# A change to a kernel

A Trainium2 kernel in raw Bass. Each change is traced through the code before it is run; then its result is given, and at the end why.

## The inputs

From the reference program:

~~~python
kernel_name = 'mk_xattn_ffn_d1_seqx_r2_0e7031'
~~~

The reference program's inputs, by name, type and shape:

~~~text
x: float32 [16, 256, 512]
ctx_1024: float32 [16, 256, 512]
L0_xattn_wq: float32 [512, 512]
L0_xattn_wk: float32 [512, 512]
L0_xattn_wv: float32 [512, 512]
L0_xattn_wo_w: float32 [512, 512]
L0_xattn_wo_b: float32 [512]
L0_ffn_W_in: float32 [512, 2048]
L0_ffn_b_in: float32 [2048]
L0_ffn_W_out: float32 [2048, 512]
L0_ffn_b_out: float32 [512]
~~~

## The kernel

This version passes the check below. Parts that the changes do not touch are left out, as marked.

~~~python
from contextlib import ExitStack
import numpy as np
import concourse.bass as bass
from concourse import mybir
ACT = mybir.ActivationFunctionType
ALU = mybir.AluOpType
AX_X = mybir.AxisListType.X
F32 = mybir.dt.float32
F32R = mybir.dt.float32r
BF16 = mybir.dt.bfloat16
F16 = mybir.dt.float16
I32 = mybir.dt.int32
ABSMAX = bass.bass_isa.ReduceOp.absmax
P = 128
NB, S, D = 16, 256, 512
H, DK = 16, 32
FF = 2048
TOK = NB * S
KC = D // P
NC4 = H // KC
WINDOW = 128
STACK = P // DK
MROW = 3 * DK
VW = DK + 1
GW = NC4 * VW
FC = FF // P
TT = 512
NT = TOK // TT
SUB = TT // P
KEPT = 2
SPILT = NT - KEPT
EPS = 1e-5
SCORE_SCALE = float(np.sqrt(DK))
CONSTS = 3
TABLES = 5
QMIN = 1e-8
MAGIC = 1.5 * 2.0 ** 23
NEG = float(np.finfo(np.float32).min)
RSQRT_SEED = float(0x5F3759DF)
LN_ST = 7
LN_SC = 14
# ... lines 42 to 55 left out
def build(nc, t):
# ... lines 57 to 59 left out
    x1_d = nc.dram_tensor("x1_scratch", [TOK, D], F32, kind="Internal").ap()
    x1_rows = x1_d.rearrange("(n s p) d -> n p s d", p=P, s=2)
    x1_tiles = x1_d.rearrange("(n u p) d -> n p u d", p=P, u=SUB)
    out_tiles = out_d.rearrange("(n u p) d -> n p u d", p=P, u=SUB)
    hid_d = nc.dram_tensor("hidden_scratch", [SPILT * FC, P, TT], F32, kind="Internal").ap()
    win_rows = t["winT"].rearrange("(j p) d -> j p d", p=P)
    wout_rows = t["wout"].rearrange("(j p) d -> j p d", p=P)
    with ExitStack() as ctx:
        def sem(name):
            return ctx.enter_context(nc.semaphore(name))
        def sb(name, shape, dt=F32, where=ctx):
            return where.enter_context(nc.sbuf_tensor(name, shape, dt))
# ... lines 72 to 79 left out
        tiny = sb("tiny", [P, 8])
        magic_c = sb("magic_c", [P, 1])
# ... lines 82 to 107 left out
        rt = sb("rt", [P, 2, 2, S], F32, pa)
        roped = sb("roped", [P, KC, S], F32, pa)
        w_raw = sb("w_raw", [P, D], F32, pa)
        w_q = sb("w_q", [P, D], BF16, pa)
        row_max = sb("row_max", [P, 2, H], F32, pa)
        neg_max = sb("neg_max", [P, 2, P], F32, pa)
        bn = sb("bn", [P, 2, 2, 6], F32, pa)
        mv = sb("mv", [P, 2, 2, 2], F32, pa)
        veps = sb("veps", [P, 2], F32, pa)
        rstd = sb("rstd", [P, 2], F32, pa)
        nt_t = sb("nt_t", [P, 2], F32, pa)
        nmr = sb("nmr", [P, 2], F32, pa)
        veps2 = sb("veps2", [P, 2 * NB], F32, pa)
        nt_t2 = sb("nt_t2", [P, 2 * NB], F32, pa)
        dmax = sb("dmax", [P, 2 * NB], F32, pa)
        w_s = sb("w_s", [P, 4], F32, pa)
        pa.close()
        pb = ExitStack()
        wout_int = sb("wout_int", [P, FC, D], BF16, pb)
        h_kept = sb("h_kept", [P, KEPT * FC, TT], F32, pb)
        xq = sb("xq", [P, 2, SUB, D], F32, pb)
        qT_hi = sb("qT_hi", [P, 2, KC, TT], BF16, pb)
        qT_lo = sb("qT_lo", [P, 2, KC, TT], BF16, pb)
        h_ring = sb("h_ring", [P, 4, TT], F32, pb)
        wo_raw = sb("wo_raw", [P, 2, D], F32, pb)
        b_out = sb("b_out", [P, D], F32, pb)
        hmax = sb("hmax", [P, NT * FC], F32, pb)
        x_a = sb("x_a", [P, 2 * NB], F32, pb)
        x_b = sb("x_b", [P, 2 * NB], F32, pb)
        g_scale = sb("g_scale", [P, FC], F32, pb)
        wout_amax = sb("wout_amax", [P, FC], F32, pb)
        wout_pow = sb("wout_pow", [P, FC], F32, pb)
        wout_man = sb("wout_man", [P, FC], F32, pb)
        wp_s = sb("wp_s", [P, 2, 4], F32, pb)
        h_int = sb("h_int", [P, 4, TT], F32, pb)
        g_hi = sb("g_hi", [P, 4, TT], F16, pb)
        g_lo = sb("g_lo", [P, 4, TT], F16, pb)
        o_out = sb("o_out", [P, 2, D], F32, pb)
        pb.close()
        bank = [ctx.enter_context(nc.psum_tensor(f"bank{i}", [P, 512], F32)) for i in range(8)]
        ring = bank[0:2]
# ... lines 149 to 161 left out
        v_mm, o_mm, v_done = sem("v_mm"), sem("o_mm"), sem("v_done")
        qk_mm = {n: sem(n + "_mm") for n in ("q", "k")}
        rope_step = {n: sem(f"rope_{n}_step") for n in ("q", "k")}
        hi_done = {n: sem(n + "_hi_done") for n in ("q", "k")}
# ... lines 166 to 174 left out
        passed = sem("passed")
        b_in_sem = [sem(f"xq_in{i}") for i in range(2)]
        wo_raw_in = [sem(f"wo_raw_in{i}") for i in range(2)]
        bset, bset_pool = sem("bset"), sem("bset_pool")
        z_done, z_round, qt_mm, qt_hi, qt_lo = (sem(n) for n in ("z_done", "z_round", "qt_mm", "qt_hi", "qt_lo"))
        h_mm, gelu_done, hmax_done = sem("h_mm"), sem("gelu_done"), sem("hmax_done")
        h_out = [sem(f"h_out{i}") for i in range(4)]
        wo_chain = sem("wo_chain")
        cset, cset_pool = sem("cset"), sem("cset_pool")
        h_in = [sem(f"h_in{i}") for i in range(4)]
        xc_in = [sem(f"xc_in{i}") for i in range(2)]
        xc_b = sem("xc_b")
        hint_done, g_done, ghi_done, glo_done, y_mm, y_done = (
            sem(n) for n in ("hint_done", "g_done", "ghi_done", "glo_done", "y_mm", "y_done"))
        y_out = [sem(f"y_out{i}") for i in range(2)]
        ROPE_OPS = 6
        WQ_OPS = 7
        WO_OPS = 8
        LN2_OPS = 5
        STAGED = 16 * (STACK - 1)
        SLOT = {"k": 0, "q": 1}
        ORDER = [NC4 * c + i for i in range(NC4) for c in range(KC)]
        def steps(e, step):
            step(0, 0, False, False, True, True)
            step(1, 1, False, True, True, True)
            with e.Fori(1, NB // 2 - 1) as i:
                step(2 * i, 0, True, True, True, True)
                step(2 * i + 1, 1, True, True, True, True)
            step(NB - 2, 0, True, True, True, False)
            step(NB - 1, 1, True, True, False, False)
        def wait(e, s, value):
            if isinstance(value, int) and value <= 0:
                return
            e.wait_ge(s, value)
        def chain(e, s, base, separate=False):
            n = [0]
            def link(ins):
                n[0] += 1
                ins.then_inc(s, 1)
                e.wait_ge(s, base + n[0])
                if separate:
                    apart(e)
            link.count = n
            return link
        def rsqrt_seed(dve, link, v, r):
            link(dve.tensor_scalar(r.bitcast(I32), v.bitcast(I32), 1, None, ALU.logical_shift_right))
            link(dve.tensor_scalar(r.bitcast(I32), r.bitcast(I32), -1.0, RSQRT_SEED, ALU.mult, ALU.add))
        def rsqrt(e, link, v, r, tmp):
            for _ in range(3):
                link(e.tensor_tensor(tmp, r, r, ALU.mult))
                link(e.tensor_tensor(tmp, tmp, v, ALU.mult))
                link(e.tensor_scalar(tmp, tmp, -0.5, 1.5, ALU.mult, ALU.add))
                link(e.tensor_tensor(r, r, tmp, ALU.mult))
        def apart(e):
            e.sem_inc(passed, 1)
# ... lines 230 to 236 left out
        def _(sp):
            def load_ctx(j):
                wait(sp, c_lo, 2 * j)
                sp.dma_start(ctx_raw[:], ctx_cols[:, :, bass.ds(j * S, S)]).then_inc(ctx_in, 16)
            def load_xln(j):
                wait(sp, xt_mm, 2 * j)
                sp.dma_start(x_ln[:], x_rows[bass.ds(j, 1)].rearrange("o p s d -> p (o s) d")).then_inc(xln_in, 16)
            def load_xres(j):
                wait(sp, x1_out, 16 * j)
                apart(sp)
                wait(sp, y2_done, 2 * j)
                sp.dma_start(x_res[:], x_rows[bass.ds(j, 1)].rearrange("o p s d -> p (o s) d")).then_inc(xres_in, 16)
            def store_x1(j):
                sp.wait_ge(res_done, 2 * j + 2)
                sp.dma_start(x1_rows[bass.ds(j, 1)].rearrange("o p s d -> p (o s) d"), x_res[:]).then_inc(x1_out, 16)
            def load_win(j):
                wait(sp, wq_chain, WQ_OPS * j)
                sp.dma_start(w_raw[:], win_rows[bass.ds(j, 1)].rearrange("o p d -> p (o d)")).then_inc(win_in, 16)
            def stage_group(n, j, i):
                rows = slice(DK * i, DK * (i + 1))
                if i == 0:
                    sp.wait_ge(lo_done[n], 2 * (j + 1))
                    apart(sp)
                wait(sp, stacked[n], NC4 * j + i)
                for r, part in enumerate({"k": (part_hi, part_lo, part_hi), "q": (part_hi, part_hi, part_lo)}[n]):
                    sp.dma_start(stage[DK * r:DK * (r + 1), SLOT[n]], part[n][rows].bitcast(F32)).then_inc(stage_in[n], 16)
            wsrc = {n: t[n].rearrange("(c p) e -> p c e", p=P) for n in ("wk", "wq", "wv", "wo")}
            load_xln(0)
            sp.dma_start(ident[:], t["c_ident"]).then_inc(ident_in, 16)
            load_ctx(0)
            for n in ("wk", "wq", "wv"):
                sp.dma_start(weight_stage[n], wsrc[n]).then_inc(w_in[n], 16)
            sp.dma_start(rope[:].rearrange("p a b s -> p a (b s)"), t["c_rope"]).then_inc(c_in, 16)
            sp.dma_start(mask[:], t["c_mask"]).then_inc(c_in, 16)
            sp.dma_start(sel[:], t["c_sel"]).then_inc(c_in, 16)
            sp.dma_start(wo_b[:], t["wo_b"]).then_inc(c_in, 16)
            sp.dma_start(b_in[:], t["b_in"]).then_inc(c_in, 16)
            load_xln(1)
            load_ctx(1)
            load_win(0)
            sp.wait_ge(w_lo_done, 2)
            sp.dma_start(weight_stage["wo"], wsrc["wo"]).then_inc(w_in["wo"], 16)
            sp.wait_ge(w_lo_done, 3)
            stage_group("k", 0, 0)
            stage_group("q", 0, 0)
# ... lines 282 to 285 left out
            stage_group("k", 0, 3)
            def step(b, has_o, has_proj, has_xt, has_next):
                stage_group("q", b, 2)
                if has_o:
                    load_xres(b - 1)
                stage_group("q", b, 3)
                if has_xt:
                    load_xln(b + 2)
                if has_proj:
                    stage_group("k", b + 1, 0)
                    stage_group("k", b + 1, 1)
                    stage_group("q", b + 1, 0)
                    stage_group("k", b + 1, 2)
                if has_next:
                    load_ctx(b + 3)
                if has_proj:
                    stage_group("q", b + 1, 1)
                    stage_group("k", b + 1, 3)
                    load_win(b + 1)
                if has_o:
                    store_x1(b - 1)
            step(0, False, True, True, True)
            step(1, True, True, True, True)
            with sp.Fori(1, NB // 2 - 2) as i:
                step(2 * i, True, True, True, True)
                step(2 * i + 1, True, True, True, True)
            for b in range(NB - 4, NB):
                step(b, True, b + 1 < NB, b + 2 < NB, b + 3 < NB)
            load_xres(NB - 1)
            store_x1(NB - 1)
            sp.wait_ge(x1_out, 16 * NB)
            sp.wait_ge(a_done, 4)
            sp.dma_start(b_out[:], t["b_out"]).then_inc(b_out_in, 16)
            def load_xq(n, par):
                wait(sp, qt_mm, n - 1)
                sp.dma_start(xq[:, par], x1_tiles[bass.ds(n, 1)].rearrange("o p u d -> p (o u) d")).then_inc(b_in_sem[par], 16)
            def load_wout(j, par):
                wait(sp, wo_chain, WO_OPS * (j - 1))
                sp.dma_start(wo_raw[:, par], wout_rows[bass.ds(j, 1)].rearrange("o p d -> p (o d)")).then_inc(wo_raw_in[par], 16)
            def store_hidden(n):
                for f in range(FC):
                    sp.wait_ge(gelu_done, FC * n + f + 1)
                    sp.dma_start(hid_d[bass.ds(FC * n + f, 1)].rearrange("o p t -> p (o t)"), h_ring[:, f % 4]).then_inc(h_out[f % 4], 16)
            def tile_b(n, par, spilt, more):
                load_wout(2 * n, 0)
                load_wout(2 * n + 1, 1)
                if spilt:
                    store_hidden(n)
                if more:
                    load_xq(n + 2, par)
            load_xq(0, 0)
            load_xq(1, 1)
            tile_b(0, 0, True, True)
            tile_b(1, 1, True, True)
            with sp.Fori(1, SPILT // 2) as i:
                tile_b(2 * i, 0, True, True)
                tile_b(2 * i + 1, 1, True, True)
            for n in range(SPILT, NT):
                tile_b(n, n % 2, False, n + 2 < NT)
            def load_xc(i, par, tile):
                wait(sp, qt_mm, NT)
                wait(sp, y_done, SUB * (i - 1))
                sp.dma_start(xq[:, par], x1_tiles[bass.ds(tile, 1)].rearrange("o p u d -> p (o u) d")).then_inc(xc_in[par], 16)
            def store_y(i, tile):
                for u in range(SUB):
                    sp.wait_ge(y_done, SUB * i + u + 1)
                    sp.dma_start(out_tiles[bass.ds(tile, 1), :, u].rearrange("o p d -> p (o d)"), o_out[:, u % 2]).then_inc(y_out[u % 2], 16)
            load_xc(0, 0, SPILT)
            load_xc(1, 1, SPILT + 1)
            for i in range(KEPT):
                store_y(i, SPILT + i)
                load_xc(i + 2, i % 2, SPILT + i + 2 if i + 2 < KEPT else i + 2 - KEPT)
            for i in range(SPILT):
                store_y(KEPT + i, i)
                if i + 2 < SPILT:
                    load_xc(KEPT + i + 2, i % 2, i + 2)
            for q in y_out:
                sp.wait_ge(q, 16 * NT * SUB // 2)
        @block.tensor
        def _(pe):
            def split3(out, lhs, rhs, first, last):
                (l_hi, l_lo), (r_hi, r_lo) = lhs, rhs
                pe.matmul(out, l_hi, r_hi, start=first, stop=False)
                pe.matmul(out, l_hi, r_lo, start=False, stop=False)
                return pe.matmul(out, l_lo, r_hi, start=False, stop=last)
            def x_transposes(j, s):
                if s == 0:
                    pe.wait_ge(ln1_norm, 2 * j + 2)
                    wait(pe, wt_done, j - 1)
                    wait(pe, rope_step["q"], ROPE_OPS * j)
                for c in range(KC):
                    mm = pe.transpose(q_bank[s][:, c * P:(c + 1) * P], x_ln[:, s, c * P:(c + 1) * P], ident[:])
                mm.then_inc(xt_mm, 1)
            def o_transposes(j, s):
                if s == 0:
                    pe.wait_ge(onorm, NC4 * (j + 1))
                for c in range(KC):
                    mm = pe.transpose(pv_bank[s][:, c * P:(c + 1) * P], o_n[:, s, c].rearrange("p i d -> p (i d)"), ident[:])
                mm.then_inc(ot_mm, 1)
# ... lines 385 to 393 left out
            def qk_tile(j, which, half):
# ... lines 395 to 405 left out
                for a in range(2):
                    e = slice((2 * half + a) * P, (2 * half + a + 1) * P)
                    for c in range(KC):
                        mm = split3(dst[:, a * S:(a + 1) * S], (w_hi[w][:, c, e], w_lo[w][:, c, e]),
                                    (src[0][:, c], src[1][:, c]), c == 0, c == KC - 1)
                mm.then_inc(qk_mm[which], 1)
            def o_products(j, has_proj):
                for s in range(2):
# ... lines 414 to 442 left out
            def max_transposes(b):
                pe.wait_ge(msplit, 2 * (b + 1))
                wait(pe, ot_lo, 2 * b)
                for qb in range(2):
                    mm = pe.transpose(pv_bank[1][:, qb * P:(qb + 1) * P], neg_max[:, qb], ident[:])
                mm.then_inc(mT_mm, 1)
# ... lines 449 to 498 left out
            LAG = 2
            def step(b, par, has_c, has_o, has_proj, has_xt):
                tiles = [[] for _ in range(H // 2)]
                if has_proj:
                    tiles[0] += [lambda: qk_tile(b + 1, "k", 0)]
                    tiles[1] += [lambda: qk_tile(b + 1, "k", 1)]
                    tiles[2] += [lambda: x_transposes(b + 1, 0), lambda: x_transposes(b + 1, 1)]
                if has_o:
                    tiles[2] += [lambda: o_transposes(b - 1, 0), lambda: o_transposes(b - 1, 1)]
                if has_proj:
                    tiles[3] += [lambda: qk_tile(b + 1, "q", 0)]
                    tiles[4] += [lambda: qk_tile(b + 1, "q", 1)]
                    tiles[5] += [lambda: v_tile(b + 1, 0)]
                    tiles[6] += [lambda: v_tile(b + 1, 1, range(2))]
                    tiles[7] += [lambda: v_tile(b + 1, 1, range(2, KC))]
                for n in range(H):
                    scores(b, n)
                    if n % 2:
                        for tile in tiles[n // 2]:
                            tile()
                heavy = o_products(b - 1, has_proj) if has_o else iter(())
                for _ in range(4):
                    next(heavy, None)
                max_transposes(b)
                for _ in range(2):
                    next(heavy, None)
                for n in range(H + LAG):
                    if n < H:
                        scores_t(b, n)
                    next(heavy, None)
                    if n >= LAG:
                        weighted(b, par, n - LAG)
                assert next(heavy, "none") == "none"
                w_transposes(b, has_proj)
# ... lines 533 to 540 left out
            def q_transposes(n, par):
                for u in range(SUB):
                    pe.wait_ge(z_round, SUB * n + u + 1)
                    if u == 0:
                        wait(pe, qt_lo, KC * n)
                        wait(pe, qt_hi, KC * n)
                    for c in range(KC):
                        mm = pe.transpose(bank[4 + c][:, u * P:(u + 1) * P], xq[:, par, u, c * P:(c + 1) * P], ident[:])
                mm.then_inc(qt_mm, 1)
            def hidden_chunk(n, par, f):
                if f == 0:
# ... lines 552 to 558 left out
                mm.then_inc(h_mm, 1)
            def tile_b(n, par, more):
                for f in range(FC):
                    hidden_chunk(n, par, f)
                    if f == 9 and more:
                        q_transposes(n + 1, 1 - par)
# ... lines 565 to 572 left out
            pe.wait_ge(wo_chain, WO_OPS * FC)
            pe.wait_ge(gelu_done, FC * NT)
            def tile_c(i, par):
                wait(pe, y_done, SUB * (i - 1))
                for f in range(FC):
                    pe.wait_ge(ghi_done, FC * i + f + 1)
                    pe.wait_ge(glo_done, FC * i + f + 1)
                    for u in range(SUB):
                        for part in (g_hi, g_lo):
                            mm = pe.matmul(bank[4 * par + u][:], part[:, f % 4, u * P:(u + 1) * P], wout_int[:, f],
                                           start=f == 0 and part is g_hi, stop=f == FC - 1 and part is g_lo)
                    mm.then_inc(y_mm, 1)
# ... lines 585 to 590 left out
        def _(act):
            def split_hi(which, j):
                act.wait_ge(rope_step[which], ROPE_OPS * (j + 1))
                wait(act, stage_in[which], STAGED * NC4 * j)
                act.copy(part_hi[which][:], roped[:]).then_inc(hi_done[which], 1)
            def ctx_hi(j):
                act.wait_ge(ctx_in, 16 * (j + 1))
                wait(act, v_mm, 2 * j)
                act.copy(cT_hi[:], ctx_raw[:]).then_inc(c_hi, 1)
            def norm1(j):
                act.wait_ge(ln1_chain, LN_SC * (j + 1))
                for s in range(2):
                    act.activation(x_ln[:, s], x_ln[:, s], ACT.Identity, bias=nmr[:, s:s + 1],
                                   scale=rstd[:, s:s + 1]).then_inc(ln1_norm, 1)
            def lead(src, s, done):
                act.copy(t_hi[:, :, s * P:(s + 1) * P], src[s][:].rearrange("p (c t) -> p c t", c=KC)).then_inc(done, 1)
            def xt_lead(j, s):
                act.wait_ge(xt_mm, 2 * j + s + 1)
                lead(q_bank, s, xt_hi)
            def ot_lead(j, s, has_q):
                act.wait_ge(ot_mm, 2 * j + s + 1)
                if s == 0 and has_q:
                    act.wait_ge(qk_mm["q"], 2 * (j + 3))
                lead(pv_bank, s, ot_hi)
            def v_copy(j, par, s):
                act.wait_ge(v_mm, 2 * j + s + 1)
                act.copy(v_sb[:, par, s, :, 0:DK], kv_bank[s][:].rearrange("p (h d) -> p h d", h=H)).then_inc(v_done, 1)
            def centre(j, s):
                if s == 0:
                    act.wait_ge(ln2_chain, LN2_OPS * (j + 1) - 1)
                    wait(act, dmax_done, 2 * j)
                act.activation(rt[:, s].rearrange("p c t -> p (c t)"), x_res[:, s], ACT.Identity, bias=mv[:, 1, s, 0:1], scale=-1.0).then_inc(y2_done, 1)
            def max_copy(b, i):
                act.wait_ge(mT_mm, b + 1)
                act.copy(q_st[MROW:P, i::NC4, :],
                         pv_bank[1][MROW:P, 0:S].rearrange("p (o t) -> p o t", o=1).to_broadcast([P - MROW, KC, S])).then_inc(mT_done, 1)
            def stack_q(j, i):
                act.wait_ge(stage_in["q"], STAGED * (NC4 * j + i + 1))
                wait(act, st_mm, H * (j - 1) + KC * (i + 1))
                act.copy(q_st[0:MROW, i::NC4, :], stage[0:MROW, SLOT["q"]]).then_inc(stacked["q"], 1)
            def softmax_exp(b, n):
                act.wait_ge(st_mm, H * b + n + 1)
                wait(act, pv_mm, H * b + n - 3)
                act.activation(probs[:, n % 4].rearrange("p k q -> p (k q)"), ring[n % 2][:], ACT.Exp,
                               scale=SCORE_SCALE).then_inc(exp_done, 1)
            act.wait_ge(xln_in, 16)
            norm1(0)
            ctx_hi(0)
            xt_lead(0, 0)
            xt_lead(0, 1)
            def weight_hi(n):
                act.wait_ge(w_in[n], 16)
                act.copy(w_hi[n][:], weight_stage[n]).then_inc(w_hi_done, 1)
            for n in ("wk", "wq", "wv"):
                weight_hi(n)
            split_hi("k", 0)
            split_hi("q", 0)
            weight_hi("wo")
            v_copy(0, 0, 0)
            v_copy(0, 0, 1)
            ctx_hi(1)
            stack_q(0, 0)
            stack_q(0, 1)
            def step(b, par, has_c, has_o, has_proj, has_xt):
                if has_proj:
                    norm1(b + 1)
                stack_q(b, 2)
                if has_c:
                    centre(b - 2, 0)
                    centre(b - 2, 1)
                if has_proj:
                    xt_lead(b + 1, 0)
                    xt_lead(b + 1, 1)
                stack_q(b, 3)
                if has_proj:
                    split_hi("k", b + 1)
                if has_o:
                    ot_lead(b - 1, 0, has_proj)
                    ot_lead(b - 1, 1, has_proj)
                if has_proj:
                    v_copy(b + 1, 1 - par, 0)
                    v_copy(b + 1, 1 - par, 1)
                max_copy(b, 0)
                for n in range(H):
                    softmax_exp(b, n)
                    if n in (1, 3, 5):
                        max_copy(b, (n + 1) // 2)
                    if n == 4 and has_proj:
                        split_hi("q", b + 1)
                    if n == 8 and has_xt:
                        ctx_hi(b + 2)
                    if n == 13 and has_proj:
                        stack_q(b + 1, 0)
                act.wait_ge(wt_mm, b + 1)
                act.copy(win_int[:, :, bass.ds(b * P, P)],
                         q_bank[0][:].bitcast(BF16)[:, 0:D].rearrange("p (c f) -> p c f", c=KC)).then_inc(wt_done, 1)
                if has_proj:
                    stack_q(b + 1, 1)
            steps(act, step)
            centre(NB - 2, 0)
            centre(NB - 2, 1)
            ot_lead(NB - 1, 0, False)
            ot_lead(NB - 1, 1, False)
            centre(NB - 1, 0)
            centre(NB - 1, 1)
# ... lines 696 to 699 left out
            def scale_tile(n, par):
                act.wait_ge(b_in_sem[par], 8 * n + (16 if par == 0 else 8))
                for u in range(SUB):
                    col = bass.ds(SUB * n + u, 1)
                    act.activation(xq[:, par, u], xq[:, par, u], ACT.Identity, bias=x_b[:, col],
                                   scale=x_a[:, col]).then_inc(z_done, 1)
            def lead(n, par):
                act.wait_ge(qt_mm, n + 1)
                for c in range(KC):
                    act.copy(qT_hi[:, par, c], bank[4 + c][:]).then_inc(qt_hi, 1)
            def tile_b(n, par, spilt, more):
                for f in range(FC):
                    act.wait_ge(h_mm, FC * n + f + 1)
                    if spilt:
                        if f < 4:
                            wait(act, h_out[f], 64 * n)
                            wait(act, hmax_done, FC * n + f - 3)
                        else:
                            act.wait_ge(h_out[f % 4], 64 * n + 16 * (f // 4))
                            act.wait_ge(hmax_done, FC * n + f - 3)
                        dst = h_ring[:, f % 4]
                    else:
                        dst = h_kept[:, (n - SPILT) * FC + f]
                    act.activation(dst, bank[f % 4][:], ACT.Gelu, bias=b_in[:, f:f + 1],
                                   scale=g_scale[:, f:f + 1]).then_inc(gelu_done, 1)
                    if f == 4 and more:
                        scale_tile(n + 1, 1 - par)
                    if f == 11 and more:
                        lead(n + 1, 1 - par)
            scale_tile(0, 0)
            lead(0, 0)
            tile_b(0, 0, True, True)
            tile_b(1, 1, True, True)
            with act.Fori(1, SPILT // 2) as i:
                tile_b(2 * i, 0, True, True)
                tile_b(2 * i + 1, 1, True, True)
            for n in range(SPILT, NT):
                tile_b(n, n % 2, False, n + 1 < NT)
            act.wait_ge(cset, 4)
            def load_hidden(n, f):
                act.dma_start(h_ring[:, f % 4], hid_d[bass.ds(FC * n + f, 1)].rearrange("o p t -> p (o t)")).then_inc(h_in[f % 4], 16)
            for q in h_out:
                act.wait_ge(q, 16 * SPILT * FC // 4)
            for f in range(4):
                load_hidden(0, f)
            def lead_c(i, f):
                act.wait_ge(g_done, FC * i + f + 1)
                if f >= 4:
                    act.wait_ge(y_mm, FC * i + f - 3)
                else:
                    wait(act, y_mm, FC * i + f - 3)
                act.copy(g_hi[:, f % 4], h_int[:, f % 4]).then_inc(ghi_done, 1)
            def tile_c(i, src, spilt, more):
                for f in range(FC + 1):
                    if f < FC:
                        if spilt:
                            act.wait_ge(h_in[f % 4], 64 * src + 16 * (f // 4) + 16)
                        wait(act, glo_done, FC * i + f - 3)
                        wait(act, ghi_done, FC * i + f - 3)
                        chunk = h_ring[:, f % 4] if spilt else h_kept[:, FC * src + f]
                        act.activation(h_int[:, f % 4], chunk, ACT.Identity, bias=magic_c[:], scale=tiny[:, 5:6]).then_inc(hint_done, 1)
                    if f >= 1:
                        lead_c(i, f - 1)
                        if spilt and (more or f - 1 + 4 < FC):
                            act.wait_ge(hint_done, FC * i + f)
                            n, g = (src, f + 3) if f + 3 < FC else (src + 1, f + 3 - FC)
                            load_hidden(n, g)
            for i in range(KEPT):
                tile_c(i, i, False, True)
            with act.Fori(0, SPILT - 1) as i:
                tile_c(KEPT + i, i, True, True)
            tile_c(NT - 1, SPILT - 1, True, False)
        @block.vector
        def _(dve):
            def moments(link, src, which):
                for s in range(2):
                    link(dve.bn_stats(bn[:, which, s], src[:, s]))
                for s in range(2):
                    apart(dve)
                    link(dve.bn_aggr(mv[:, which, s], bn[:, which, s]))
            def ln1_moments(j):
                dve.wait_ge(xln_in, 16 * (j + 1))
                wait(dve, ln1_chain, LN_SC * j)
                link = chain(dve, ln1_moment, LN_ST * j)
                moments(link, x_ln, 0)
                wait(dve, ln1_norm, 2 * j)
                apart(dve)
                link(dve.tensor_scalar(veps[:], mv[:, 0, :, 1], EPS, None, ALU.add))
                rsqrt_seed(dve, link, veps[:], rstd[:])
                assert link.count[0] == LN_ST
            def ln2_moments(j):
                dve.wait_ge(res_done, 2 * (j + 1))
                wait(dve, y2_done, 2 * j)
                link = chain(dve, ln2_chain, LN2_OPS * j)
                moments(link, x_res, 1)
                link(dve.tensor_copy(ln2_mv[:, bass.ds(2 * j, 2)], mv[:, 1]))
                assert link.count[0] == LN2_OPS
            def largest(j, s):
                dve.wait_ge(y2_done, 2 * j + s + 1)
                dve.tensor_reduce(dmax[:, bass.ds(2 * j + s, 1)], rt[:, s].rearrange("p c t -> p (c t)"), AX_X, ALU.max,
                                  apply_absolute_value=True).then_inc(dmax_done, 1)
            def residual(j, s):
                dve.wait_ge(o_mm, 2 * j + s + 1)
                if s == 0:
                    dve.wait_ge(xres_b, 2 * (j + 1))
                dve.tensor_tensor(x_res[:, s], kv_bank[s][:], x_res[:, s], ALU.add).then_inc(res_done, 1)
            def row_maxima(b, n):
                h = ORDER[n]
                dve.wait_ge(s_mm, H * b + n + 1)
                apart(dve)
                for qb in range(2):
                    sc = ring[n % 2][:, qb * S:(qb + 1) * S]
                    dve.tensor_tensor_reduce(sc, sc, mask[:, qb], 1.0, NEG, ALU.add, ALU.max,
                                             row_max[:, qb, h:h + 1]).then_inc(max_done, 1)
            def split_max(b):
                dve.wait_ge(max_done, 2 * H * (b + 1))
                dve.tensor_scalar(neg_max[:, :, MROW:MROW + H].bitcast(F32R), row_max[:], -1.0, None, ALU.mult).then_inc(msplit, 1)
                dve.wait_ge(msplit, 2 * b + 1)
                dve.scalar_tensor_tensor(out=neg_max[:, :, MROW + H:P].bitcast(F32R), in0=row_max[:], scalar=-1.0,
                                         in1=neg_max[:, :, MROW:MROW + H], op0=ALU.mult, op1=ALU.subtract).then_inc(msplit, 1)
            def stack_k(j, i):
                dve.wait_ge(stage_in["k"], STAGED * (NC4 * j + i + 1))
                wait(dve, st_mm, H * (j - 1) + KC * (i + 1))
                dve.tensor_copy(k_st[0:MROW, i::NC4, :], stage[0:MROW, SLOT["k"]]).then_inc(stacked["k"], 1)
            def rotate(j, which, half):
                base = ROPE_OPS * j + 3 * half
                a, b = (z[:].rearrange("p (c s) -> p c s", c=2) for z in (q_bank if which == "q" else kv_bank))
                cos, sin = rope[:, 0], rope[:, 1]
                s = rope_step[which]
                if half == 0:
                    dve.wait_ge(qk_mm[which], 2 * (j + 1))
                    if which == "k":
                        wait(dve, lo_done["q"], 2 * j)
                        wait(dve, dmax_done, 2 * (j - 2))
                    else:
                        dve.wait_ge(lo_done["k"], 2 * (j + 1))
                dve.tensor_tensor(rt[:, 0], a, (cos, sin)[half], ALU.mult).then_inc(s, 1)
                dve.tensor_tensor(rt[:, 1], b, (sin, cos)[half], ALU.mult).then_inc(s, 1)
                dve.wait_ge(s, base + 2)
                dve.tensor_tensor(roped[:, 2 * half:2 * half + 2], rt[:, 0], rt[:, 1],
                                  (ALU.subtract, ALU.add)[half]).then_inc(s, 1)
                dve.wait_ge(s, base + 3)
            def rest(src, s, lead, count, done):
                dve.wait_ge(lead, count)
                tok = slice(s * P, (s + 1) * P)
                dve.tensor_tensor(t_lo[:, :, tok], src[s][:].rearrange("p (c t) -> p c t", c=KC),
                                  t_hi[:, :, tok].bitcast(F32), ALU.subtract).then_inc(done, 1)
            def xt_rest(j, s):
                rest(q_bank, s, xt_hi, 2 * j + s + 1, xt_lo)
            def ot_rest(j, s):
                rest(pv_bank, s, ot_hi, 2 * j + s + 1, ot_lo)
            def normalise(b, i):
                src = pv_bank[i % 2][:, 0:2 * GW].rearrange("p (q c e) -> p q c e", q=2, c=KC)
                dve.wait_ge(pv_mm, H * b + KC * (i + 1))
                wait(dve, onorm, NC4 * b + i)
                dve.reciprocal(o_rec[:], src[:, :, :, DK:VW]).then_inc(rec_done, 1)
                dve.wait_ge(rec_done, NC4 * b + i + 1)
                dve.tensor_tensor(o_n[:, :, :, i], src[:, :, :, 0:DK], o_rec[:].to_broadcast([P, 2, KC, DK]), ALU.mult).then_inc(onorm, 1)
            def quantise_win(b):
                dve.wait_ge(win_in, 16 * (b + 1))
# ... lines 860 to 862 left out
                link(dve.reciprocal(w_s[:, 2:3], w_s[:, 1:2]))
                link(dve.tensor_scalar(w_s[:, 3:4], w_s[:, 2:3], 127.0, None, ALU.mult))
                link(dve.tensor_scalar(w_raw[:], w_raw[:], w_s[:, 3:4], MAGIC, ALU.mult, ALU.add))
                wait(dve, wt_mm, b)
                link(dve.tensor_scalar(w_q[:], w_raw[:], MAGIC, None, ALU.subtract))
                link(dve.tensor_copy(win_amax[:, bass.ds(b, 1)], w_s[:, 1:2]))
                assert link.count[0] == WQ_OPS
            ln1_moments(0)
            dve.memset(neg_max[:], 0.0).then_inc(const_done, 1)
            dve.memset(magic_c[:], MAGIC).then_inc(const_done, 1)
            dve.wait_ge(ident_in, 16)
            dve.tensor_copy(ident_b[:], ident[:]).then_inc(const_done, 1)
            dve.wait_ge(const_done, CONSTS)
            def weight_lo(i, n):
                dve.wait_ge(w_hi_done, i + 1)
                dve.tensor_tensor(w_lo[n][:], weight_stage[n], w_hi[n][:].bitcast(F32), ALU.subtract).then_inc(w_lo_done, 1)
            xt_rest(0, 0)
            xt_rest(0, 1)
            for i, n in enumerate(("wk", "wq", "wv")):
                weight_lo(i, n)
            dve.wait_ge(w_lo_done, 1)
            dve.memset(v_sb[:, :, :, :, DK:VW], 1.0).then_inc(ones_done, 1)
            dve.wait_ge(c_in, 16 * TABLES)
            for which in ("k", "q"):
                rotate(0, which, 0)
                rotate(0, which, 1)
            weight_lo(3, "wo")
            ln1_moments(1)
            for i in range(NC4):
                stack_k(0, i)
            def step(b, par, has_c, has_o, has_proj, has_xt):
                between = {p: [] for p in range(H // 2)}
                if has_c:
                    between[0] += [lambda: ln2_moments(b - 2)]
                    between[3] += [lambda: largest(b - 2, 0), lambda: largest(b - 2, 1)]
                if has_proj:
                    between[2] += [lambda: xt_rest(b + 1, 0), lambda: xt_rest(b + 1, 1)]
                    between[3] += [lambda: rotate(b + 1, "k", 0)]
                    between[4] += [lambda: rotate(b + 1, "k", 1)]
                if has_o:
                    between[5] += [lambda: ot_rest(b - 1, 0), lambda: ot_rest(b - 1, 1)]
                for n in range(H):
                    row_maxima(b, n)
                    if n % 2:
                        for work in between[n // 2]:
                            work()
                split_max(b)
                if has_proj:
                    rotate(b + 1, "q", 0)
                    rotate(b + 1, "q", 1)
                    stack_k(b + 1, 0)
                quantise_win(b)
                normalise(b, 0)
                if has_xt:
                    ln1_moments(b + 2)
                if has_proj:
                    stack_k(b + 1, 1)
                if has_o:
                    residual(b - 1, 0)
                normalise(b, 1)
                if has_proj:
                    stack_k(b + 1, 2)
                normalise(b, 2)
                if has_o:
                    residual(b - 1, 1)
                normalise(b, 3)
                if has_proj:
                    stack_k(b + 1, 3)
# ... lines 931 to 950 left out
            dve.wait_ge(a_done, 4)
            dve.tensor_reduce(tiny[:, 0:1], ymax[:], AX_X, ALU.max).then_inc(bset, 1)
            dve.wait_ge(bset_pool, 1)
            link = chain(dve, bset, 1)
# ... lines 955 to 959 left out
            link(dve.tensor_scalar(tiny[:, 6:7], tiny[:, 2:3], 1.0 / 32767.0, 1.0 / 127.0, ALU.mult, ALU.mult))
            dve.tensor_scalar(g_scale[:], win_amax[:], tiny[:, 6:7], None, ALU.mult).then_inc(bset, 1)
            def round_tile(n, par):
                for u in range(SUB):
                    dve.wait_ge(z_done, SUB * n + u + 1)
                    dve.tensor_scalar(xq[:, par, u], xq[:, par, u], MAGIC, MAGIC, ALU.add, ALU.subtract).then_inc(z_round, 1)
            def rest(n, par):
                for c in range(KC):
                    dve.wait_ge(qt_hi, KC * n + c + 1)
                    dve.tensor_tensor(qT_lo[:, par, c], bank[4 + c][:], qT_hi[:, par, c], ALU.subtract).then_inc(qt_lo, 1)
            def quantise_wout(j, par):
                link = chain(dve, wo_chain, WO_OPS * j)
                col = bass.ds(j, 1)
                s = wp_s[:, par]
                dve.wait_ge(wo_raw_in[par], 8 * j + (16 if par == 0 else 8))
                link(dve.tensor_reduce(s[:, 0:1], wo_raw[:, par], AX_X, ALU.max, apply_absolute_value=True))
                link(dve.tensor_scalar(s[:, 1:2], s[:, 0:1], QMIN, None, ALU.max))
# ... lines 977 to 983 left out
                assert link.count[0] == WO_OPS
            def tile_b(n, par, spilt, more):
                for f in range(FC):
                    dve.wait_ge(gelu_done, FC * n + f + 1)
                    src = h_ring[:, f % 4] if spilt else h_kept[:, (n - SPILT) * FC + f]
                    dve.tensor_reduce(hmax[:, bass.ds(FC * n + f, 1)], src, AX_X, ALU.max,
                                      apply_absolute_value=True).then_inc(hmax_done, 1)
                    if f == 5 and more:
                        round_tile(n + 1, 1 - par)
                    if f == 7:
                        quantise_wout(2 * n, 0)
                    if f == 11 and more:
                        rest(n + 1, 1 - par)
                    if f == 14:
                        quantise_wout(2 * n + 1, 1)
# ... lines 999 to 1001 left out
            tile_b(1, 1, True, True)
            with dve.Fori(1, SPILT // 2) as i:
                tile_b(2 * i, 0, True, True)
                tile_b(2 * i + 1, 1, True, True)
            for n in range(SPILT, NT):
                tile_b(n, n % 2, False, n + 1 < NT)
            dve.wait_ge(hmax_done, FC * NT)
            dve.tensor_reduce(tiny[:, 0:1], hmax[:], AX_X, ALU.max).then_inc(cset, 1)
            dve.wait_ge(cset_pool, 1)
            link = chain(dve, cset, 1)
            link(dve.tensor_scalar(tiny[:, 2:3], tiny[:, 1:2], QMIN, None, ALU.max))
            link(dve.reciprocal(tiny[:, 3:4], tiny[:, 2:3]))
            link(dve.tensor_scalar(tiny[:, 5:6], tiny[:, 3:4], 32767.0, None, ALU.mult))
            link(dve.tensor_scalar(tiny[:, 6:7], tiny[:, 2:3], 2.0 / 32767.0, None, ALU.mult))
            link(dve.tensor_scalar(wout_man[:].bitcast(I32), wout_amax[:].bitcast(I32), 0x007FFFFF, 0x3F800000,
                                   ALU.bitwise_and, ALU.bitwise_or))
            link(dve.tensor_scalar(wout_man[:], wout_man[:], 0.5, None, ALU.mult))
            def integers(i, f):
                dve.wait_ge(hint_done, FC * i + f + 1)
                dve.tensor_scalar(h_int[:, f % 4], h_int[:, f % 4], MAGIC, wout_man[:, f:f + 1],
                                  ALU.subtract, ALU.mult).then_inc(g_done, 1)
            def result(i, par):
                dve.wait_ge(y_mm, FC * (i + 1))
                dve.wait_ge(xc_b, SUB * (i + 1))
                for u in range(SUB):
                    if u < 2:
                        wait(dve, y_out[u], 32 * i)
                    else:
                        dve.wait_ge(y_out[u % 2], 32 * i + 16)
                    dve.scalar_tensor_tensor(out=o_out[:, u % 2], in0=bank[4 * par + u][:], scalar=tiny[:, 6:7],
                                             in1=xq[:, par, u], op0=ALU.mult, op1=ALU.add).then_inc(y_done, 1)
            def tile_c(i, par, has_last):
                for f in range(FC):
                    integers(i, f)
                    dve.wait_ge(ghi_done, FC * i + f + 1)
                    dve.tensor_tensor(g_lo[:, f % 4], h_int[:, f % 4], g_hi[:, f % 4], ALU.subtract).then_inc(glo_done, 1)
                    if f == 4 and has_last:
                        result(i - 1, 1 - par)
            tile_c(0, 0, False)
            tile_c(1, 1, True)
            with dve.Fori(1, NT // 2) as i:
                tile_c(2 * i, 0, True)
                tile_c(2 * i + 1, 1, True)
            result(NT - 1, 1)
        @block.gpsimd
        def _(pool):
            def split_lo(which, j, half):
                c = slice(2 * half, 2 * half + 2)
                if half == 0:
                    pool.wait_ge(hi_done[which], j + 1)
                pool.tensor_tensor(part_lo[which][:, c], roped[:, c], part_hi[which][:, c].bitcast(F32), ALU.subtract).then_inc(lo_done[which], 1)
            def ctx_lo(j, half):
                c = slice(2 * half, 2 * half + 2)
                if half == 0:
                    pool.wait_ge(c_hi, j + 1)
                pool.tensor_tensor(cT_lo[:, c], ctx_raw[:, c], cT_hi[:, c].bitcast(F32), ALU.subtract).then_inc(c_lo, 1)
            def bias_x(j):
                pool.wait_ge(xres_in, 16 * (j + 1))
                for s in range(2):
                    pool.tensor_tensor(x_res[:, s], x_res[:, s], wo_b[:], ALU.add).then_inc(xres_b, 1)
            def ln1_scale(j):
                pool.wait_ge(ln1_moment, LN_ST * (j + 1))
                link = chain(pool, ln1_chain, LN_SC * j, separate=True)
                apart(pool)
                rsqrt(pool, link, veps[:], rstd[:], nt_t[:])
                link(pool.tensor_tensor(nmr[:], mv[:, 0, :, 0], rstd[:], ALU.mult))
                link(pool.tensor_scalar(nmr[:], nmr[:], -1.0, None, ALU.mult))
                assert link.count[0] == LN_SC
            def band(b, n):
                pool.wait_ge(exp_done, H * b + n + 1)
                apart(pool)
                lower, upper = probs[:, n % 4, 0, P:2 * P], probs[:, n % 4, 1, 0:P]
                pool.affine_select(out=lower, in_=lower, compare_op=ALU.is_ge, fill=0.0, base=0,
                                   pattern=[[-1, P]], channel_multiplier=1).then_inc(p_ready, 1)
                pool.affine_select(out=upper, in_=upper, compare_op=ALU.is_ge, fill=0.0, base=0,
                                   pattern=[[1, P]], channel_multiplier=-1).then_inc(p_ready, 1)
# ... lines 1078 to 1089 left out
            def step(b, par, has_c, has_o, has_proj, has_xt):
                if has_proj:
                    ln1_scale(b + 1)
                if has_o:
                    bias_x(b - 1)
                if has_proj:
                    split_lo("k", b + 1, 0)
                    split_lo("k", b + 1, 1)
                for n in range(H):
                    band(b, n)
                    if n in (5, 6) and has_proj:
                        split_lo("q", b + 1, n - 5)
                    if n in (9, 11) and has_xt:
                        ctx_lo(b + 2, (n - 9) // 2)
# ... lines 1104 to 1107 left out
            pool.wait_ge(bset, 1)
            pool.partition_all_reduce(tiny[:, 1:2], tiny[:, 0:1], P, ABSMAX).then_inc(bset_pool, 1)
            pool.wait_ge(cset, 1)
            pool.partition_all_reduce(tiny[:, 1:2], tiny[:, 0:1], P, ABSMAX).then_inc(cset_pool, 1)
            pool.wait_ge(b_out_in, 16)
            def bias_tile(i, par):
                pool.wait_ge(xc_in[par], 8 * i + (16 if par == 0 else 8))
                for u in range(SUB):
                    pool.tensor_tensor(xq[:, par, u], xq[:, par, u], b_out[:], ALU.add).then_inc(xc_b, 1)
            with pool.Fori(0, NT // 2) as i:
                bias_tile(2 * i, 0)
                bias_tile(2 * i + 1, 1)
_WEIGHTS = {"wq": "L0_xattn_wq", "wk": "L0_xattn_wk", "wv": "L0_xattn_wv", "wo": "L0_xattn_wo_w"}
def kernel(**inputs):
# ... lines 1122 to 1127 left out
    arrays["wo_b"] = np.tile(a["L0_xattn_wo_b"], (P, 1))
# ... lines 1129 to 1131 left out
    arrays["b_out"] = np.tile(a["L0_ffn_b_out"], (P, 1))
# ... lines 1133 to 1135 left out
    t = {n: nc.dram_tensor("in_" + n, v.shape, mybir.dt.from_np(v.dtype), kind="ExternalInput").ap()
         for n, v in arrays.items()}
    t["out"] = nc.dram_tensor("out_0", (TOK, D), F32, kind="ExternalOutput").ap()
# ... lines 1139 to 1142 left out
~~~

## The check

Each version is built for the chip and then run in the instruction-level simulator with its race detector on. The run must end, and the outputs must be finite and agree with the reference within bounds. A version can fail by a data race, a semaphore race, a deadlock, NaN or inf, wrong values, a read of memory that it has not written, or a refusal by the build. The simulator fills memory that was never written with NaN and refuses most reads of bytes that still belong to an earlier tile. The race detector takes semaphore waits and drains, with what follows from them, as order. Queue order serves between TensorE's matmuls and transposes, except in the row-tile case below; on another engine it does not order a compute instruction's write after an earlier compute instruction's read, whatever the distance. It also counts as data races, when nothing orders them, two engines on one PSUM bank and 32-partition quadrant, reads included; two matmuls from different row tiles of one tiling mode into one bank and quadrant; and two Pool instructions in which different Q7 cores both read or both write the same 16 partitions, the cores being counted from each operand's start partition. A wait on an engine's compute instruction covers its earlier compute instructions. Most reads of SBUF or PSUM bytes last written under another tensor's name are refused, padding included.

## Change 1, to the kernel above

~~~diff
--- before.py
+++ after.py
@@ -123,9 +123,9 @@
         w_s = sb("w_s", [P, 4], F32, pa)
         pa.close()
         pb = ExitStack()
+        xq = sb("xq", [P, 2, SUB, D], F32, pb)
         wout_int = sb("wout_int", [P, FC, D], BF16, pb)
         h_kept = sb("h_kept", [P, KEPT * FC, TT], F32, pb)
-        xq = sb("xq", [P, 2, SUB, D], F32, pb)
         qT_hi = sb("qT_hi", [P, 2, KC, TT], BF16, pb)
         qT_lo = sb("qT_lo", [P, 2, KC, TT], BF16, pb)
         h_ring = sb("h_ring", [P, 4, TT], F32, pb)
@@ -190,6 +190,7 @@
         ROPE_OPS = 6
         WQ_OPS = 7
         WO_OPS = 8
+        AHEAD = 2
         LN2_OPS = 5
         STAGED = 16 * (STACK - 1)
         SLOT = {"k": 0, "q": 1}
@@ -260,6 +261,9 @@
                 wait(sp, stacked[n], NC4 * j + i)
                 for r, part in enumerate({"k": (part_hi, part_lo, part_hi), "q": (part_hi, part_hi, part_lo)}[n]):
                     sp.dma_start(stage[DK * r:DK * (r + 1), SLOT[n]], part[n][rows].bitcast(F32)).then_inc(stage_in[n], 16)
+            def load_xq(n, par):
+                wait(sp, qt_mm, n - 1)
+                sp.dma_start(xq[:, par], x1_tiles[bass.ds(n, 1)].rearrange("o p u d -> p (o u) d")).then_inc(b_in_sem[par], 16)
             wsrc = {n: t[n].rearrange("(c p) e -> p c e", p=P) for n in ("wk", "wq", "wv", "wo")}
             load_xln(0)
             sp.dma_start(ident[:], t["c_ident"]).then_inc(ident_in, 16)
@@ -310,15 +314,16 @@
                 step(2 * i, True, True, True, True)
                 step(2 * i + 1, True, True, True, True)
             for b in range(NB - 4, NB):
+                if b == NB - 1:
+                    sp.wait_ge(qk_mm["k"], 2 * NB)
+                    load_xq(0, 0)
+                    load_xq(1, 1)
                 step(b, True, b + 1 < NB, b + 2 < NB, b + 3 < NB)
             load_xres(NB - 1)
             store_x1(NB - 1)
             sp.wait_ge(x1_out, 16 * NB)
             sp.wait_ge(a_done, 4)
             sp.dma_start(b_out[:], t["b_out"]).then_inc(b_out_in, 16)
-            def load_xq(n, par):
-                wait(sp, qt_mm, n - 1)
-                sp.dma_start(xq[:, par], x1_tiles[bass.ds(n, 1)].rearrange("o p u d -> p (o u) d")).then_inc(b_in_sem[par], 16)
             def load_wout(j, par):
                 wait(sp, wo_chain, WO_OPS * (j - 1))
                 sp.dma_start(wo_raw[:, par], wout_rows[bass.ds(j, 1)].rearrange("o p d -> p (o d)")).then_inc(wo_raw_in[par], 16)
@@ -333,8 +338,6 @@
                     store_hidden(n)
                 if more:
                     load_xq(n + 2, par)
-            load_xq(0, 0)
-            load_xq(1, 1)
             tile_b(0, 0, True, True)
             tile_b(1, 1, True, True)
             with sp.Fori(1, SPILT // 2) as i:
@@ -749,26 +752,31 @@
                 else:
                     wait(act, y_mm, FC * i + f - 3)
                 act.copy(g_hi[:, f % 4], h_int[:, f % 4]).then_inc(ghi_done, 1)
-            def tile_c(i, src, spilt, more):
-                for f in range(FC + 1):
-                    if f < FC:
-                        if spilt:
-                            act.wait_ge(h_in[f % 4], 64 * src + 16 * (f // 4) + 16)
-                        wait(act, glo_done, FC * i + f - 3)
-                        wait(act, ghi_done, FC * i + f - 3)
-                        chunk = h_ring[:, f % 4] if spilt else h_kept[:, FC * src + f]
-                        act.activation(h_int[:, f % 4], chunk, ACT.Identity, bias=magic_c[:], scale=tiny[:, 5:6]).then_inc(hint_done, 1)
-                    if f >= 1:
-                        lead_c(i, f - 1)
-                        if spilt and (more or f - 1 + 4 < FC):
-                            act.wait_ge(hint_done, FC * i + f)
-                            n, g = (src, f + 3) if f + 3 < FC else (src + 1, f + 3 - FC)
-                            load_hidden(n, g)
+            def scale_c(i, f, src, spilt):
+                if spilt:
+                    act.wait_ge(h_in[f % 4], 64 * src + 16 * (f // 4) + 16)
+                wait(act, glo_done, FC * i + f - 3)
+                wait(act, ghi_done, FC * i + f - 3)
+                chunk = h_ring[:, f % 4] if spilt else h_kept[:, FC * src + f]
+                act.activation(h_int[:, f % 4], chunk, ACT.Identity, bias=magic_c[:], scale=tiny[:, 5:6]).then_inc(hint_done, 1)
+            def tile_c(i, src, spilt, following):
+                for f in range(FC):
+                    if f + AHEAD < FC:
+                        scale_c(i, f + AHEAD, src, spilt)
+                    elif following:
+                        scale_c(i + 1, f + AHEAD - FC, *following)
+                    lead_c(i, f)
+                    if spilt and (following or f + 4 < FC):
+                        act.wait_ge(hint_done, FC * i + f + 1)
+                        n, g = (src, f + 4) if f + 4 < FC else (src + 1, f + 4 - FC)
+                        load_hidden(n, g)
+            for f in range(AHEAD):
+                scale_c(0, f, 0, False)
             for i in range(KEPT):
-                tile_c(i, i, False, True)
+                tile_c(i, i, False, (i + 1, False) if i + 1 < KEPT else (0, True))
             with act.Fori(0, SPILT - 1) as i:
-                tile_c(KEPT + i, i, True, True)
-            tile_c(NT - 1, SPILT - 1, True, False)
+                tile_c(KEPT + i, i, True, (i + 1, True))
+            tile_c(NT - 1, SPILT - 1, True, None)
         @block.vector
         def _(dve):
             def moments(link, src, which):
@@ -894,7 +902,7 @@
                 between = {p: [] for p in range(H // 2)}
                 if has_c:
                     between[0] += [lambda: ln2_moments(b - 2)]
-                    between[3] += [lambda: largest(b - 2, 0), lambda: largest(b - 2, 1)]
+                    between[6] += [lambda: largest(b - 2, 0), lambda: largest(b - 2, 1)]
                 if has_proj:
                     between[2] += [lambda: xt_rest(b + 1, 0), lambda: xt_rest(b + 1, 1)]
                     between[3] += [lambda: rotate(b + 1, "k", 0)]
@@ -1030,18 +1038,24 @@
                         dve.wait_ge(y_out[u % 2], 32 * i + 16)
                     dve.scalar_tensor_tensor(out=o_out[:, u % 2], in0=bank[4 * par + u][:], scalar=tiny[:, 6:7],
                                              in1=xq[:, par, u], op0=ALU.mult, op1=ALU.add).then_inc(y_done, 1)
-            def tile_c(i, par, has_last):
+            def tile_c(i, par, has_last, has_next):
                 for f in range(FC):
-                    integers(i, f)
+                    if f + 1 < FC:
+                        integers(i, f + 1)
+                    elif has_next:
+                        integers(i + 1, 0)
                     dve.wait_ge(ghi_done, FC * i + f + 1)
                     dve.tensor_tensor(g_lo[:, f % 4], h_int[:, f % 4], g_hi[:, f % 4], ALU.subtract).then_inc(glo_done, 1)
                     if f == 4 and has_last:
                         result(i - 1, 1 - par)
-            tile_c(0, 0, False)
-            tile_c(1, 1, True)
-            with dve.Fori(1, NT // 2) as i:
-                tile_c(2 * i, 0, True)
-                tile_c(2 * i + 1, 1, True)
+            integers(0, 0)
+            tile_c(0, 0, False, True)
+            tile_c(1, 1, True, True)
+            with dve.Fori(1, NT // 2 - 1) as i:
+                tile_c(2 * i, 0, True, True)
+                tile_c(2 * i + 1, 1, True, True)
+            tile_c(NT - 2, 0, True, True)
+            tile_c(NT - 1, 1, True, False)
             result(NT - 1, 1)
         @block.gpsimd
         def _(pool):
~~~

### Trace

1. Hunks, in diff order.
 - `xq` ([P,2,4,512] F32, 16 KiB per partition) moves to the front of the second overlay; `wout_int` and `h_kept` shift up by 16 KiB.
 - `AHEAD = 2` is added.
 - SP: `load_xq` is defined earlier. `load_xq(0,0)` and `load_xq(1,1)` move into phase A, before step 15, behind `qk_mm["k"] >= 32`. Touches `xq`, `x1_d`, `b_in_sem`.
 - ACT phase C: `scale_c` runs two chunks ahead of `lead_c`. Touches `h_int`, `h_ring`, `hint_done`, `h_in`, `glo_done`, `ghi_done`.
 - DVE phase A: `largest(b - 2, s)` moves from `between[3]` to `between[6]`. Touches `rt`, `dmax`, `dmax_done`.
 - DVE phase C: `integers` runs one chunk ahead, and the loop is peeled at its end. Touches `h_int`, `g_done`, `glo_done`.

2. Layout of `xq`. The total of the overlay is unchanged, since one tensor only changes place. Its new bytes lie under the first 16 KiB of the `pa` overlay, whose first tensors are in a left-out part. The wait suggests the `wk` weights, but that cannot be settled from the printed lines.

3. Can the new SP wait block? `qk_mm["k"] >= 32` needs `qk_tile(15,"k",·)`, issued in PE step 14. SP step 14 contains `stage_group("k", 15, 0)`, which waits `lo_done["k"] >= 32`. That follows `hi_done`, `rope_step` and `dve.wait_ge(qk_mm[which], 2 * (j + 1))` with j=15. So the value has been reached before SP arrives at this wait, and it adds no blocking.

4. Is the DRAM data there for the early loads? `x1_tiles[0]` and `[1]` are rows of blocks 0 to 3. SP step 14 runs `load_xres(13)`, which waits `x1_out >= 208`; at that point exactly 13 stores (0 to 12) have been issued, so the full count means all of them landed. The Trainium skill (DMA: Bandwidth & Descriptors) gives the full completion count as proof of landing. With only 13 stores issued, no later store can fill the count. Blocks 0 to 3 are covered. `b_in_sem[0]` and `[1]` each become 16, which is what ACT waits for (8·0+16 and 8·1+8).

5. ACT phase C, first trips. Before the loop: scale 0 and scale 1. At f=0: scale 2, lead 0 (needs `g_done >= 1`). At f=2: scale 4 into slot 0, waiting `glo_done >= 1` and `ghi_done >= 1`. DVE: `integers(0,0)`, `integers(0,1)`, then `ghi_done >= 1`, g_lo 0. `integers(0,1)` needs `hint_done >= 2`, produced in the prologue. There is no cycle: scale f+2 needs g_lo f-2, g_lo f needs lead f, and lead f needs integers f, which DVE issued one trip earlier. Slot 0 is rewritten only after its two readers are done.

6. Tile crossing in phase C. At i=1, f=14, scale takes (2, 0) with src 0 spilt: `h_in[0] >= 16`, from the initial `load_hidden(0,0)`. For a spilt tile at f=12, `load_hidden(src+1, 0)` is issued after `hint_done >= FC*i+13`; scale of that chunk follows at f=14 and waits `h_in[0] >= 64*(src+1)+16`. Four loads per slot per tile give 64, so the count matches. The last tile has `following` None: loads stop at f=11 and scales at f=13.

7. DVE peeling in phase C. Tiles 0 and 1, then the Fori over i=1..NT//2-2 = 1..2 (NT = 8) gives tiles 2 to 5, then 6 and 7. All eight are covered, with `integers(7,15)` issued at f=14. `result(i-1)` at f=4 waits `y_mm >= 16*i`, whose g_hi and g_lo inputs were all issued in tile i-1. No cycle arises.

8. The move of `largest`. Who else touches `rt` between slots 3 and 6? `between[3] += [lambda: rotate(b + 1, "k", 0)]` writes `rt[:, 0]` and `rt[:, 1]`. Before the change the list for slot 3 was largest, largest, rotate. Now rotate comes at n=7 and largest at n=13. Does a line guard `rt`? In `rotate`, for "k" and half 0: `wait(dve, dmax_done, 2 * (j - 2))`.

9. Values of that wait, with j = b+1.
 - b=0: j=1, value -2, skipped by `wait`. has_c is False.
 - b=1: j=2, value 0, skipped. has_c is False.
 - b=2 (first Fori trip, i=1, `step(2 * i, 0, True, True, True, True)`): j=3, the value evaluates to 2. It is a loop expression, so the int test does not skip it, and `wait_ge(dmax_done, 2)` is emitted.

10. Who raises `dmax_done` to 2? Among the printed lines, only `largest`, by one per call. `largest(0,0)` and `largest(0,1)` belong to b=2, where has_c is first True. They now sit in `between[6]`, run after `row_maxima(2, 13)`, on the same DVE stream and after the rotate of `between[3]`. At b=2 the semaphore is 0, because no earlier step ran `largest`. In general rotate(b+1) needs 2(b-1), which is exactly the count after largest(b-2): DVE waits for its own later instruction.

11. Could something let DVE pass? The wait is on the DVE instruction stream itself and later DVE instructions cannot overtake it; the Trainium skill (PSUM page) calls the VectorE queue strict FIFO. The left-out DVE lines 931 to 950 lie after the body printed for the step; apart from the call that runs the steps, they likely come after this wait. None of the printed ACT, PE, Pool or SP code increments `dmax_done`. ACT only waits on it, in `centre`: for j=0 the value is 0.

12. Consequence. DVE stops at n=7 of block 2. `row_maxima(2, 8)` and later never issue, so `msplit` stays below 6 and PE's `max_transposes(2)` waits at `pe.wait_ge(msplit, 2 * (b + 1))`, if its score tiles have not stopped it already. ACT stops at `max_copy(2, 0)` on `mT_mm >= 3` at the latest. Pool and SP follow. Nothing releases DVE.

13. Weighing. The unresolved placement of `xq` under the left-out `pa` tensors is met only at block 15, which is never reached; the phase C rewiring closes on its counts. The self-wait on `dmax_done` occurs at block 2 on every schedule. The forecast is a deadlock: DVE waits in `rotate(3, "k", 0)` for the two `largest(0, ·)` instructions queued behind it.

Verdict before the run: it deadlocks (chance of passing: 2 in 100).

### Result

The version deadlocked.

~~~text
DeadlockException: Deadlock detected!
simulate(): machine quiescent with 13 timeline(s) still parked — deadlock:
  Core 0: DVE waits for an instruction of its own.
  The program has branches, so an instruction said to be still to come may never run.
  Core 0: DVE is stuck at I-7901 (TensorTensor, kernel.py:844): dmax_done (Sem122) is 0 and must be >= 2. DVE I-7968 (TensorReduce, kernel.py:807) would add 1, but comes 52 instructions after this wait, on the same engine; 11 more instructions would add to it.
  Core 0: ACT is stuck at I-5639 (RegisterAlu, just before kernel.py:598): rope_k_step (Sem138) is 18 and must be >= 24. DVE I-7901 (TensorTensor, kernel.py:844) would add 1, but DVE is stuck at it; 17 more instructions would add to it.
  Core 0: SP is stuck at I-233 (EventSemaphore, just before kernel.py:2
~~~

## Trying a fix

Step 10 found it: DVE I-7901 needs `dmax_done` at 2, but I-7968, in `largest(0, 0)`, comes 52 instructions later. ACT's 24 against 18 on `rope_k_step` follows; the SP entry is cut. A repair must put `largest` before `rotate` overwrites `rt`, so it returns to slot 3.

~~~diff
--- before.py
+++ after.py
@@ -903,5 +903,5 @@
                 if has_c:
                     between[0] += [lambda: ln2_moments(b - 2)]
-                    between[6] += [lambda: largest(b - 2, 0), lambda: largest(b - 2, 1)]
+                    between[3] += [lambda: largest(b - 2, 0), lambda: largest(b - 2, 1)]
                 if has_proj:
                     between[2] += [lambda: xt_rest(b + 1, 0), lambda: xt_rest(b + 1, 1)]
~~~

Both `largest` calls again precede `rotate(b + 1, "k", 0)` in slot 3, so block 2 raises `dmax_done` to 2 before the wait, and `rt` is read before it is overwritten. The counts of phase C close. The remaining risk is the early `load_xq`: the bytes under `xq` belong to left-out tensors, likely the `wk` weights, and `qk_mm["k"]` may not cover all their readers. A race there was hidden by the deadlock. Chance of passing: 77 in 100.

The patched version passed the check.

The run confirms that restoring `largest` to slot 3 removes the deadlock, and it reports no race behind it, so the sentence before the run that a race at the early `load_xq` was hidden by the deadlock was wrong; the patched version was not run on a chip. The patch cures the fault and gives up only the later place of `largest`. Slot 2 would also come before the rotate, but was not run. The `wk` weights under `xq` were a guess at left-out lines, which the pass does not identify.

## Why change 1 failed

The deciding rule is that an engine cannot pass its own wait, which the message shows by "on the same engine". In the kernel before the change `largest` was appended to slot 3 ahead of the rotate, so the count was there on arrival. The Trainium skill's page on debugging hangs names unsatisfiable semaphore waits as a cause of hangs, so a chip would hang too (not run).

The trace in hindsight. Steps 8 to 10 decided it and hold. Step 12 names `max_copy(2, 0)` as ACT's latest stop; the message shows an earlier one, in `split_hi("k", 3)`, which that wording allows. Step 2 left open which left-out tensors lie under the moved `xq`; the failing run never reached block 15. The patched version keeps that move, the early loads and the phase C reordering, so its pass supports steps 3 to 7 in the simulator.

To carry over. When work is moved later within one engine's stream, list each semaphore it increments and find every wait on it in the same stream, and every wait there that another engine releases only after those increments; evaluate each from the first block where its value is positive, and see whether the increments it needs still come before it.
